# A change to a kernel

A Trainium2 kernel in Tile. Each change is traced through the code before it is run; then its result is given, and at the end why.

## The inputs

From the reference program:

~~~python
kernel_name = 'mk_conv_attn_hybrid_d2_conv_nhwc384_2615e8'
~~~

The reference program's inputs, by name, type and shape:

~~~text
x: float32 [4, 32, 32, 384]
L0_conv_w_q: float32 [384, 384]
L0_conv_b_q: float32 [384]
L0_conv_w_off0: float32 [3, 3, 64, 384]
L0_conv_b_off0: float32 [384]
L0_conv_ln_g: float32 [384]
L0_conv_ln_b: float32 [384]
L0_conv_w_offp: float32 [64, 2]
L0_conv_w_k: float32 [384, 384]
L0_conv_b_k: float32 [384]
L0_conv_w_v: float32 [384, 384]
L0_conv_b_v: float32 [384]
L0_conv_w_out: float32 [384, 384]
L0_conv_b_out: float32 [384]
L0_conv_rpe: float32 [63, 63, 6]
L1_attn_qkv_w: float32 [384, 1152]
L1_attn_qkv_b: float32 [1152]
L1_attn_proj_w: float32 [384, 384]
L1_attn_proj_b: float32 [384]
L1_attn_lambda_k1: float32 [12, 32]
L1_attn_lambda_v1: float32 [12, 32]
L1_attn_lambda_k2: float32 [12, 32]
L1_attn_lambda_v2: float32 [12, 32]
L1_ffn_gate_w: float32 [384, 4]
L1_ffn_gate_b: float32 [4]
L1_ffn_w1: float32 [4, 384, 1536]
L1_ffn_b1: float32 [4, 1536]
L1_ffn_w2: float32 [4, 1536, 384]
L1_ffn_b2: float32 [4, 384]
~~~

## The kernel

This version passes the check below. Parts that the changes do not touch are left out, as marked.

~~~python
import math
from contextlib import ExitStack
import numpy as np
import concourse.bass as bass
import concourse.tile as tile
from concourse import mybir
from concourse.masks import make_identity
from concourse._compat import with_exitstack
F32 = mybir.dt.float32
I32 = mybir.dt.int32
AF = mybir.ActivationFunctionType
ALU = mybir.AluOpType
AX = mybir.AxisListType
PSUM = bass.MemoryType.PSUM
DRAM = bass.MemoryType.DRAM
P = 128
B, HI, WI, NC = 4, 32, 32, 384
N = HI * WI
NB = N // P
CK = NC // P
G, GC = 6, 64
WP = WI + 2
NPIX = (HI + 1) * WP
R_IN = 25
U_LO = 46
U_N = 96
F_N = 64
WIN = 33
WROWS = 33
H1, D1 = 12, 32
E_N, HID = 4, 1536
HC = HID // P
CAP = N * B + 512
ROWS = E_N * CAP + 2048
PHASES = [(0, 512, 1), (1, 512, 4), (2, 512, 4), (3, 512, 4), (3, 256, 9)]
N_BLK = sum(p[2] for p in PHASES)
def bc(ap, axis, n):
    dims = [list(d) for d in ap.ap]
    dims.insert(axis, [0, n])
    return bass.AP(ap.tensor, ap.offset, dims)
# ... lines 41 to 49 left out
):
    nc = tc.nc
    ctx.enter_context(nc.allow_non_contiguous_dma(reason="images and small vectors"))
    dram = ctx.enter_context(tc.tile_pool(name="dram", bufs=1, space=DRAM))
    const = ctx.enter_context(tc.tile_pool(name="const", bufs=1))
# ... lines 55 to 57 left out
    ident = const.tile([P, P], F32, tag="ident", name="ident")
    make_identity(nc, ident)
    ones = const.tile([P, P], F32, tag="ones", name="ones")
    nc.vector.memset(ones, 1.0)
    BK, BV, BQ, BO = CK, 2 * CK, 3 * CK, 4 * CK
    B1 = BO + G
    NROW = B1 + E_N * HC
    cols = const.tile([P, NROW], F32, tag="cols", name="cols")
    ab_ctx = ExitStack()
    ab = ab_ctx.enter_context(tc.tile_pool(name="ab", bufs=1, side="right"))
    bw = [ab.tile([P, NB, G, 4], F32, tag=f"bw{b}", name=f"bw{b}") for b in range(B)]
    widx = [ab.tile([P, NB, G], I32, tag=f"widx{b}", name=f"widx{b}") for b in range(B)]
    q_d = [dram.tile([CK, P, N], F32, tag=f"q_d{b}", name=f"q_d{b}") for b in range(B)]
    k_d = [dram.tile([CK, P, N], F32, tag=f"k_d{b}", name=f"k_d{b}") for b in range(B)]
    v_d = [dram.tile([N, NC], F32, tag=f"v_d{b}", name=f"v_d{b}") for b in range(B)]
    img = [dram.tile([G * NPIX, 2 * GC], F32, tag=f"img{b}", name=f"img{b}") for b in range(B)]
    x1_d = [dram.tile([N, NC], F32, tag=f"x1_d{b}", name=f"x1_d{b}") for b in range(B)]
    table = dram.tile([G * F_N * U_N, WIN], F32, tag="table", name="table")
    tn_d = dram.tile([B * N, NC], F32, tag="tn_d", name="tn_d")
    tab_d = dram.tile([ROWS, 4], F32, tag="tab_d", name="tab_d")
    b1_d = dram.tile([E_N, P, HC], F32, tag="b1_d", name="b1_d")
    def row_bcast(dst, src):
        nc.scalar.dma_start(dst, bc(src, 0, P))
    def rstd_of(pool, var, eps, shape, name):
        a = pool.tile(shape, F32, tag="rs_a", name=f"{name}_a")
        nc.vector.tensor_scalar(a, var, eps, None, ALU.add)
        r = pool.tile(shape, F32, tag="rs_r", name=f"{name}_r")
        nc.scalar.activation(r, a, AF.Sqrt)
        nc.vector.reciprocal(r, r)
        t = pool.tile(shape, F32, tag="rs_t", name=f"{name}_t")
        nc.vector.tensor_tensor(t, r, r, ALU.mult)
        nc.vector.tensor_tensor(t, t, a, ALU.mult)
        nc.vector.tensor_scalar(t, t, -0.5, 1.5, ALU.mult, ALU.add)
        nc.vector.tensor_tensor(r, r, t, ALU.mult)
        return r
    with tc.tile_pool(name="a_w", bufs=1) as aw, tc.tile_pool(name="a_1", bufs=1) as a1, tc.tile_pool(
        name="a_2", bufs=2
    ) as a2, tc.tile_pool(name="a_s", bufs=2) as asm, tc.tile_pool(
        name="a_mm", bufs=4, space=PSUM
    ) as pmm, tc.tile_pool(name="a_tr", bufs=2, space=PSUM) as ptr, tc.tile_pool(
        name="a_st", bufs=2, space=PSUM
    ) as pst:
        xin = []
        for b in range(B):
            t = a2.tile([P, NB, NC], F32, tag="xin", name=f"x{b}")
            nc.sync.dma_start(t, xs_in[b].rearrange("(k p) c -> p k c", p=P))
            xin.append(t)
        rows = aw.tile([NROW, P], F32, tag="rows", name="rows")
        for at, src, n in (
            (0, b_q, CK),
            (BK, b_k, CK),
            (BV, b_v, CK),
            (BQ, qkv_b[0:NC], CK),
        ):
# ... lines 112 to 117 left out
        pt = ptr.tile([P, 512], F32, tag="tr", name="pt_rows")
# ... lines 119 to 121 left out
        wq = aw.tile([P, CK, NC], F32, tag="wq", name="wq")
        nc.sync.dma_start(wq, w_q.rearrange("(a p) d -> p a d", p=P))
        wc = aw.tile([P, 9, CK, GC], F32, tag="wc", name="wc")
# ... lines 125 to 128 left out
        wk = aw.tile([P, CK, NC], F32, tag="wk", name="wk")
        nc.sync.dma_start(wk, w_k.rearrange("(a p) d -> p a d", p=P))
        wv = aw.tile([P, CK, NC], F32, tag="wv", name="wv")
        nc.sync.dma_start(wv, w_v.rearrange("(a p) d -> p a d", p=P))
        lng = aw.tile([P, NC], F32, tag="lng", name="lng")
        row_bcast(lng, ln_g)
        lnb = aw.tile([P, NC], F32, tag="lnb", name="lnb")
        row_bcast(lnb, ln_b)
        wp = aw.tile([P, GC, 2], F32, tag="wp", name="wp")
        row_bcast(wp.rearrange("p c t -> p (c t)"), w_offp.rearrange("c t -> (c t)"))
        ref = aw.tile([P, NB, 2], F32, tag="ref", name="ref")
        nc.scalar.dma_start(ref, c_ref)
        base = aw.tile([P, 2, G], F32, tag="base", name="base")
        nc.scalar.dma_start(base, c_base)
        up = aw.tile([R_IN, U_N], F32, tag="up", name="up")
        nc.gpsimd.dma_start(up, c_up)
        r_sb = aw.tile([R_IN, R_IN, G], F32, tag="r_sb", name="r_sb")
        nc.gpsimd.dma_start(r_sb, rpe[0:R_IN, 0:R_IN, :])
        pu = pmm.tile([P, 512], F32, tag="mm", name="pu")
# ... lines 148 to 150 left out
        u1 = aw.tile([U_N, G, R_IN], F32, tag="u1", name="u1")
# ... lines 152 to 154 left out
        uh = aw.tile([U_N, G, R_IN], F32, tag="uh", name="uh")
        nc.vector.tensor_scalar(uh, u1, 0.5, None, ALU.mult)
        u2 = aw.tile([U_N, G // 2, U_N, 2], F32, tag="u2", name="u2")
# ... lines 158 to 168 left out
        for g in range(G // 2):
            sh = aw.tile([P, U_N, WIN], F32, tag="sh", name=f"sh{g}")
            uf = u2[:, g].rearrange("u v h -> u (v h)")
            for j0 in range(0, WIN, 5):
                n = min(5, WIN - j0)
                pt = ptr.tile([P, 512], F32, tag="tr", name=f"pt_sh{g}_{j0}")
# ... lines 175 to 188 left out
        zero = aw.tile([G, GC], F32, tag="zero", name="zero")
        nc.gpsimd.memset(zero, 0.0)
        def image(b):
            return img[b].rearrange("(g y x) (e c) -> g y x e c", g=G, y=HI + 1, e=2)
# ... lines 193 to 200 left out
        def transposed(dst, src, name):
            for c in range(CK):
                pt = ptr.tile([P, 512], F32, tag="tr", name=f"pt_{name}_{c}")
                for k in range(4):
                    nc.tensor.transpose(
                        pt[:, k * P : (k + 1) * P], src[:, k, c * P : (c + 1) * P], ident
                    )
                nc.scalar.copy(dst[:, c, :], pt)
        def front(b):
            xt = xin[b]
            inv = 1.0 / (N * (NC // 32))
            def group_mean(src, name):
                ps = pst.tile([P, 512], F32, tag="st", name=f"ps_{name}")
                for k in range(NB):
                    r0 = 32 * (k % 4)
                    nc.tensor.matmul(
                        ps[r0 : r0 + 32, :NC], ones[:, :32], src(k), start=(k < 4), stop=(k >= 4)
                    )
                m = asm.tile([P, 32], F32, tag="gm", name=name)
# ... lines 220 to 222 left out
                ps = pst.tile([P, 512], F32, tag="st", name=f"ps2_{name}")
                nc.tensor.matmul(ps[:, :32], ones, m, start=True, stop=True)
                nc.vector.tensor_scalar(m, ps[:, :32], inv / 32.0, None, ALU.mult)
                return m
            def by_group(t):
                return t.rearrange("p k (g c) -> p k g c", c=12)
            def of_group(m):
                return bc(bc(m[:, :], 1, NB), 3, 12)
            m = group_mean(lambda k: xt[:, k, :], f"gmean{b}")
            yield
            xn = a1.tile([P, NB, NC], F32, tag="xn", name=f"xn{b}")
            nc.vector.tensor_tensor(by_group(xn), by_group(xt), of_group(m), ALU.subtract)
            sq = []
            for f in range(2):
                t = a2.tile([P, NB // 2, NC], F32, tag="half", bufs=1, name=f"sq{b}_{f}")
                nc.scalar.activation(t, xn[:, 4 * f : 4 * f + 4, :], AF.Square)
                sq.append(t)
            yield
            va = group_mean(lambda k: sq[k // 4][:, k % 4, :], f"gvar{b}")
            r = rstd_of(asm, va, 1e-5, [P, 32], f"grstd{b}")
            nc.vector.tensor_tensor(by_group(xn), by_group(xn), of_group(r), ALU.mult)
            yield
            xnT = a1.tile([P, CK, N], F32, tag="T", name=f"xnT{b}")
            for k0 in range(0, NB, 4):
                transposed(xnT[:, :, k0 * P : (k0 + 4) * P], xn[:, k0 : k0 + 4, :], f"xn{b}_{k0}")
            yield
            qpad = a1.tile([P, CK, WP, WP], F32, tag="qpad", name=f"qpad{b}")
            nc.gpsimd.memset(qpad, 0.0)
            for c in range(CK):
                for f in range(2):
                    ps = pmm.tile([P, 512], F32, tag="mm", name=f"psq{b}_{c}_{f}")
# ... lines 254 to 267 left out
                    qt = a2.tile([P, 512], F32, tag="kt", name=f"qt{b}_{c}_{f}")
                    nc.scalar.activation(qt, ps, AF.Identity, bias=cols[:, c : c + 1])
                    nc.sync.dma_start(q_d[b][c][:, f * 512 : (f + 1) * 512], qt)
                yield
            iv = image(b).rearrange("g y x e c -> y x e g c")
            for k in range(NB):
                for r4 in range(4):
                    for e in range(2):
                        nc.sync.dma_start(
                            iv[1 + 4 * k + r4 - e, 1 : WP - 1, e, :, :],
                            xn[32 * r4 : 32 * r4 + 32, k, :].rearrange("p (g c) -> p g c", c=GC),
                        )
            yield
            o = a1.tile([P, NB, NC], F32, tag="o", name=f"o{b}")
            oh = o.rearrange("p (f j) c -> p j f c", f=2)
            for c in range(CK):
                ps = [pmm.tile([P, 512], F32, tag="mm", name=f"pso{b}_{c}_{s}") for s in range(2)]
                for t in range(9):
                    dy, dx = divmod(t, 3)
                    for s in range(2):
                        half = slice(s * GC, (s + 1) * GC)
                        for f in range(2):
                            nc.tensor.matmul(
                                ps[s][f * GC : (f + 1) * GC, :],
                                wc[half, t, c, :],
                                qpad[half, c, 16 * f + dy : 16 * f + dy + 16, dx : dx + WI],
                                start=(t == 0),
                                stop=(t == 8),
                            )
                yield
                for s in range(2):
                    at = BO + 2 * c + s
                    oT = a2.tile([P, 512], F32, tag="oT", name=f"oT{b}_{c}_{s}")
                    nc.scalar.activation(oT, ps[s], AF.Identity, bias=cols[:, at : at + 1])
                    pt = ptr.tile([P, 512], F32, tag="tr", name=f"pt_o{b}_{c}_{s}")
                    for j in range(4):
                        nc.tensor.transpose(
                            pt[:, j * P : (j + 1) * P], oT[:, j * P : (j + 1) * P], ident
                        )
                    c0 = c * P + s * GC
                    nc.scalar.copy(
                        oh[:, :, :, c0 : c0 + GC], pt.rearrange("p (j f c) -> p j f c", j=4, f=2)
                    )
                yield
            mv = asm.tile([P, NB, 2], F32, tag="mv", name=f"omv{b}")
            for k in range(NB):
                st = asm.tile([P, 6], F32, tag="bn", name=f"obn{b}_{k}")
# ... lines 315 to 317 left out
        def tail(b):
            o, mv = normed[b]
            r = rstd_of(asm, mv[:, :, 1], 0.001, [P, NB], f"orstd{b}")
            mr = asm.tile([P, NB], F32, tag="mr", name=f"omr{b}")
# ... lines 322 to 328 left out
            nc.scalar.activation(o, o, AF.Gelu)
            yield
            off = asm.tile([P, NB, G, 2], F32, tag="off", name=f"off{b}")
            for t in range(2):
                for f in range(2):
                    blocks = slice(4 * f, 4 * f + 4)
                    pr = a2.tile([P, NB // 2, NC], F32, tag="half", bufs=1, name=f"pr{b}_{t}_{f}")
                    nc.vector.tensor_tensor(
# ... lines 337 to 343 left out
                    )
            yield
            nc.scalar.activation(off, off, AF.Tanh)
            pos = asm.tile([P, NB, G, 2], F32, tag="pos", name=f"pos{b}")
            nc.vector.tensor_scalar(pos, off, HI / 2.0, None, ALU.mult)
            nc.vector.tensor_tensor(pos, pos, bc(ref[:, :, :], 2, G), ALU.add)
            def floor(dst, src, name):
                i = asm.tile([P, NB, G, 2], I32, tag="fl_i", name=f"{name}_i")
                nc.vector.tensor_copy(i, src)
                nc.vector.tensor_copy(dst, i)
                gt = asm.tile([P, NB, G, 2], F32, tag="fl_g", name=f"{name}_g")
                nc.vector.tensor_tensor(gt, dst, src, ALU.is_gt)
                nc.vector.tensor_tensor(dst, dst, gt, ALU.subtract)
            w = asm.tile([P, NB, G, 2], F32, tag="w", name=f"w{b}")
            nc.vector.tensor_scalar(w, pos, 0.5, None, ALU.add)
            fl = asm.tile([P, NB, G, 2], F32, tag="fl", name=f"fl{b}")
# ... lines 360 to 363 left out
            w1_ = asm.tile([P, NB, G, 2], F32, tag="w1", name=f"w1{b}")
            nc.vector.tensor_scalar(w1_, w, -1.0, 1.0, ALU.mult, ALU.add)
            w4 = asm.tile([P, NB, G, 2, 2], F32, tag="w4", name=f"w4{b}")
            for s_ in range(2):
                for e in range(2):
                    nc.vector.tensor_tensor(
                        w4[:, :, :, s_, e], (w if s_ else w1_)[:, :, :, 0], (w if e else w1_)[:, :, :, 1],
                        ALU.mult,
                    )
            ad = asm.tile([P, NB, G], F32, tag="ad", name=f"ad{b}")
# ... lines 374 to 377 left out
            pidx = asm.tile([P, NB, G], I32, tag="pidx", name=f"pidx{b}")
            nc.vector.tensor_copy(pidx, ad)
            s = asm.tile([P, NB, G, 2], F32, tag="s", name=f"s{b}")
            nc.vector.tensor_scalar(s, pos, -1.0, 1.0, ALU.mult, ALU.add)
            nc.vector.tensor_scalar(s, s, float(-U_LO), float(F_N - 1 - U_LO), ALU.max, ALU.min)
            fs = asm.tile([P, NB, G, 2], F32, tag="fs", name=f"fs{b}")
# ... lines 384 to 394 left out
            for f in range(2):
                xs = a2.tile([P, NB // 2, NC], F32, tag="xs", name=f"xs{b}_{f}")
                for k4 in range(4):
                    k = 4 * f + k4
                    ga = a2.tile([P, G, 2, 2 * GC], F32, tag="ga", name=f"ga{b}_{k}")
                    for g in range(G):
                        nc.gpsimd.indirect_dma_start(
                            out=ga[:, g].rearrange("p s c -> p (s c)"),
                            out_offset=None,
# ... lines 404 to 412 left out
                    d = a2.tile([P, G, 2 * GC], F32, tag="d", name=f"d{b}_{k}")
                    nc.vector.tensor_tensor(d, ga[:, :, 0, :], ga[:, :, 1, :], ALU.add)
                    xk = xs[:, k4, :].rearrange("p (g c) -> p g c", c=GC)
                    nc.vector.tensor_tensor(xk, d[:, :, :GC], d[:, :, GC:], ALU.add)
                    yield
                xsT = a2.tile([P, CK, 512], F32, tag="xsT", name=f"xsT{b}_{f}")
                transposed(xsT, xs, f"xs{b}_{f}")
                for c in range(CK):
                    ps = pmm.tile([P, 512], F32, tag="mm", name=f"psk{b}_{c}_{f}")
# ... lines 422 to 429 left out
                    kt = a2.tile([P, 512], F32, tag="kt", name=f"kt{b}_{c}_{f}")
                    nc.scalar.activation(
                        kt, ps, AF.Identity, scale=GC**-0.5, bias=cols[:, BK + c : BK + c + 1]
                    )
                    nc.sync.dma_start(k_d[b][c][:, f * 512 : (f + 1) * 512], kt)
                for k4 in range(4):
                    k = 4 * f + k4
                    ps = pmm.tile([P, 512], F32, tag="mm", name=f"psv{b}_{k}")
# ... lines 438 to 445 left out
                    vt = a2.tile([P, NC], F32, tag="vt", name=f"vt{b}_{k}")
                    nc.scalar.copy(vt, ps[:, :NC])
                    nc.sync.dma_start(v_d[b][k * P : (k + 1) * P, :], vt)
                yield
        normed = {}
        for b in range(B + 1):
            ahead = front(b) if b < B else iter(())
            behind = tail(b - 1) if b > 0 else iter(())
            left = True
            while left:
                left = False
                for part in (ahead, ahead, behind):
                    left = next(part, part) is not part or left
    with tc.tile_pool(name="b_w", bufs=1) as bwp, tc.tile_pool(name="b_qkv", bufs=2) as bq, tc.tile_pool(
        name="b_win", bufs=4
    ) as bwin, tc.tile_pool(name="b_t", bufs=3) as bt, tc.tile_pool(name="b_o", bufs=3) as bo_, tc.tile_pool(
        name="b_s", bufs=6
    ) as bS, tc.tile_pool(name="b_m", bufs=2) as bm, tc.tile_pool(name="b_ao", bufs=1) as bao, tc.tile_pool(
        name="b_y", bufs=3
    ) as by, tc.tile_pool(name="b_ps", bufs=1, space=PSUM) as bps:
        wo = bwp.tile([P, CK, NC], F32, tag="wo", name="wo")
        nc.scalar.dma_start(wo, w_out.rearrange("(a p) d -> p a d", p=P))
        bo = bwp.tile([P, NC], F32, tag="bo", name="bo")
        row_bcast(bo, b_out)
        va = []
        for par in range(2):
            t = bwp.tile([P, NB, P], F32, tag=f"va{par}", name=f"va{par}")
            r0 = (1 - par) * GC
            nc.gpsimd.memset(t[:, :, r0 : r0 + GC], 1.0)
            va.append(t)
        table_ap = table[:, :]
        blank = bwp.tile([P, ROWS // P, 4], F32, tag="blank", name="blank")
        nc.gpsimd.memset(blank, 0.0)
        nc.gpsimd.memset(blank[:, :, 1], float(2 * B * N))
        nc.sync.dma_start(tab_d.rearrange("(p k) c -> p k c", p=P), blank)
        nc.sync.dma_start(
            b1_d.rearrange("e p a -> p e a"), cols[:, B1:NROW].rearrange("p (e a) -> p e a", e=E_N)
        )
        units = [(b, h) for b in range(B) for h in range(G)]
        ao = {}
        heads = {}
        ready = {}
        def load_v(u):
            b, h = u
            r0 = (h % 2) * GC
            nc.sync.dma_start(
                va[h % 2][:, :, r0 : r0 + GC],
                v_d[b][:, h * GC : (h + 1) * GC].rearrange("(k p) c -> p k c", p=P),
            )
        def lerp(u):
            b, h = u
            c, r0 = h // 2, (h % 2) * GC
            q = bq.tile([P, N], F32, tag="q", name=f"q{b}_{h}")
            k = bq.tile([P, NB // 2, P], F32, tag="k", name=f"k{b}_{h}")
            ks = k_d[b][c][r0 : r0 + GC, :].rearrange("p (a e j) -> p a e j", e=2, j=P)
            for e in range(2):
                half = slice(e * GC, (e + 1) * GC)
                nc.sync.dma_start(q[half, :], q_d[b][c][r0 : r0 + GC, :])
                nc.sync.dma_start(k[half], ks[:, :, e, :])
            S = []
            m = None
            for kp in range(NB // 2):
                ts, os_ = [], []
                for e in range(2):
                    nb = 2 * kp + e
                    win = bwin.tile([P, WROWS * WIN], F32, tag="win", name=f"win{b}_{h}_{nb}")
                    nc.gpsimd.indirect_dma_start(
                        out=win,
                        out_offset=None,
# ... lines 515 to 518 left out
                    t = bt.tile([P, HI, WIN], F32, tag="t", name=f"t{b}_{h}_{nb}")
# ... lines 520 to 522 left out
                    o = bo_.tile([P, HI, WI], F32, tag="o", name=f"o{b}_{h}_{nb}")
                    nc.scalar.activation(o, t[:, :, 0:WI], AF.Copy, scale=wt[2])
                    ts.append(t)
                    os_.append(o.rearrange("p y x -> p (y x)"))
                ps = [
                    bps.tile([P, N], F32, tag=f"s{e}", name=f"ps{b}_{h}_{2 * kp + e}") for e in range(2)
                ]
                for f in range(2):
                    cols_ = slice(f * 512, (f + 1) * 512)
                    for e in range(2):
                        half = slice(e * GC, (e + 1) * GC)
                        nc.tensor.matmul(
                            ps[e][:, cols_], k[half, kp, :], q[half, cols_], start=True, stop=False
                        )
                for e in range(2):
                    for f in range(2):
                        cols_ = slice(f * 512, (f + 1) * 512)
                        nc.tensor.matmul(ps[e][:, cols_], ident, os_[e][:, cols_], start=False, stop=True)
                st = bS.tile([P, 2, N], F32, tag="S", name=f"S{b}_{h}_{kp}")
                for e in range(2):
                    nc.vector.scalar_tensor_tensor(
                        st[:, e, :].rearrange("p (y x) -> p y x", x=WI),
                        ts[e][:, :, 1:WIN],
                        bw[b][:, 2 * kp + e, h, 3:4],
                        ps[e].rearrange("p (y x) -> p y x", x=WI),
                        ALU.mult,
                        ALU.add,
                    )
                S.append(st)
                if kp == 1:
                    m = bm.tile([P, 2, N], F32, tag="m", name=f"m{b}_{h}")
                    nc.vector.tensor_tensor(m, S[0], S[1], ALU.max)
                elif kp > 1:
                    nc.vector.tensor_tensor(m, m, S[kp], ALU.max)
                if kp == NB // 2 - 1:
                    nc.vector.tensor_tensor(m[:, 0, :], m[:, 0, :], m[:, 1, :], ALU.max)
                    ready[u] = S, m
                yield
        def spread(ps, col):
            for j in range(NB):
                a = col[:, j : j + 1]
                nc.tensor.matmul(
                    ps[:, j * P : (j + 1) * P],
                    bass.AP(a.tensor, a.offset, [list(a.ap[0]), [0, P]]),
                    ident,
                    start=True,
                    stop=True,
                )
        def highest(u):
            b, h = u
            m = ready[u][1]
            pm = bps.tile([P, NB, P], F32, tag="x", name=f"pm{b}_{h}")
            for j in range(NB):
                nc.tensor.transpose(pm[:, j, :], m[:, 0, j * P : (j + 1) * P], ident)
            nm = bm.tile([P, NB], F32, tag="nm", name=f"nm{b}_{h}")
            nc.vector.tensor_reduce(nm, pm, AX.X, ALU.max, negate=True)
            return nm
        later = []
        def one_later():
            if later:
                later.pop(0)()
        def soft(u, nm):
            b, h = u
            S, _ = ready.pop(u)
            pb = bps.tile([P, N], F32, tag="x", name=f"pb{b}_{h}")
            spread(pb, nm)
            pbs = bm.tile([P, N], F32, tag="pbs", bufs=1, name=f"pbs{b}_{h}")
            nc.scalar.copy(pbs, pb)
            yield
            po = [bps.tile([P, 512], F32, tag=f"o{f}", name=f"po{b}_{h}_{f}") for f in range(2)]
            for kp in range(NB // 2):
                nc.vector.tensor_tensor(S[kp], S[kp], bc((pbs if kp else pb)[:, :], 1, 2), ALU.add)
                nc.scalar.activation(S[kp], S[kp], AF.Exp)
                for e in range(2):
                    for f in range(2):
                        nc.tensor.matmul(
                            po[f],
                            va[h % 2][:, 2 * kp + e, :],
                            S[kp][:, e, f * 512 : (f + 1) * 512],
                            start=(kp == 0 and e == 0),
                            stop=(kp == NB // 2 - 1 and e == 1),
                        )
                if kp == NB // 2 - 1:
                    av = by.tile([P, N], F32, tag="av", bufs=2, name=f"av{b}_{h}")
                    for f in range(2):
                        nc.scalar.copy(av[:, f * 512 : (f + 1) * 512], po[f])
                    outputs(u, av)
                yield
        def outputs(u, av):
            b, h = u
            r0 = (h % 2) * GC
            def scaled():
                pr = bps.tile([P, NB, P], F32, tag="x", name=f"pr{b}_{h}")
                for j in range(NB):
                    nc.tensor.transpose(pr[:, j, :], av[:, j * P : (j + 1) * P], ident)
                ri = bm.tile([P, NB], F32, tag="ri", name=f"ri{b}_{h}")
                nc.vector.reciprocal(ri, pr[:, :, GC - r0])
                if h % 2 == 0:
                    heads[b] = bao.tile([P, NB, P], F32, tag="at", name=f"at{b}_{h}")
                nc.vector.tensor_tensor(
                    heads[b][:, :, r0 : r0 + GC], pr[:, :, r0 : r0 + GC], bc(ri[:, :], 2, GC), ALU.mult
                )
            def turned():
                if h == 1:
                    ao[b] = bao.tile([P, CK, N], F32, tag="ao", name=f"ao{b}")
                at = heads[b]
                pi = bps.tile([P, N], F32, tag="x", name=f"pi{b}_{h}")
                for j in range(NB):
                    nc.tensor.transpose(pi[:, j * P : (j + 1) * P], at[:, j, :], ident)
                at_ = BV + h // 2
                nc.scalar.activation(
                    ao[b][:, h // 2, :], pi, AF.Identity, bias=cols[:, at_ : at_ + 1]
                )
            def projected(j):
                py = bps.tile([P, 2, 512], F32, tag="x", name=f"y{b}_{j}")
                rows_ = slice(2 * j * P, (2 * j + 2) * P)
                xk = by.tile([P, 2, NC], F32, tag="xk", bufs=2, name=f"xk{b}_{j}")
                nc.sync.dma_start(xk, xs_in[b, rows_, :].rearrange("(k p) c -> p k c", p=P))
                nc.gpsimd.tensor_tensor(xk, xk, bc(bo[:, :], 1, 2), ALU.add)
                for i in range(2):
                    k = 2 * j + i
# ... lines 644 to 651 left out
                nc.vector.tensor_tensor(xk, py[:, :, :NC], xk, ALU.add)
                nc.sync.dma_start(x1_d[b][rows_, :].rearrange("(k p) c -> p k c", p=P), xk)
            later.append(scaled)
            if h % 2:
                later.append(turned)
            if h == G - 1:
                for j in range(NB // 2):
                    later.append(lambda j=j: projected(j))
        load_v(units[0])
        load_v(units[1])
        gens = {}
        def scores(i):
            if i < len(units):
                if i not in gens:
                    gens[i] = lerp(units[i])
                next(gens[i], None)
        for _ in range(NB // 2):
            scores(0)
        scores(1)
        nm = highest(units[0])
        for i, u in enumerate(units):
            part = soft(u, nm)
            next(part)
            scores(i + 1)
            for kp in range(NB // 2 - 1):
                next(part)
                one_later()
                if kp < 2:
                    scores(i + 1)
                    one_later()
            if i + 1 < len(units):
                scores(i + 2)
                nm = highest(units[i + 1])
            next(part)
            if i + 2 < len(units):
                load_v(units[i + 2])
        while later:
            one_later()
    ab_ctx.close()
    xpool = ctx.enter_context(tc.tile_pool(name="x", bufs=1))
    xb = []
    for b in range(B):
        t = xpool.tile([P, NB, NC], F32, tag=f"x{b}", name=f"xr{b}")
        nc.sync.dma_start(t, x1_d[b].rearrange("(k p) c -> p k c", p=P))
        xb.append(t)
    cw_ctx = ExitStack()
    cw = cw_ctx.enter_context(tc.tile_pool(name="c_w", bufs=1))
    qkvw = cw.tile([P, CK, 3 * NC], F32, tag="qkvw", name="qkvw")
    nc.scalar.dma_start(qkvw, qkv_w.rearrange("(a p) d -> p a d", p=P))
    projw = cw.tile([P, CK, NC], F32, tag="projw", name="projw")
    nc.scalar.dma_start(projw, proj_w.rearrange("(a p) d -> p a d", p=P))
    bkv = cw.tile([P, 2 * NC], F32, tag="bkv", name="bkv")
    row_bcast(bkv, qkv_b[NC : 3 * NC])
    bproj = cw.tile([P, NC], F32, tag="bproj", name="bproj")
    row_bcast(bproj, proj_b)
    gm = cw.tile([P, CK, P], F32, tag="gm", name="gm")
    nc.scalar.dma_start(gm, bc(c_gauss, 1, CK))
    lam = []
    for n, (lk, lv) in enumerate(((lam_k1, lam_v1), (lam_k2, lam_v2))):
        lt = []
        for src in (lk, lv):
            t = cw.tile([P, CK, D1], F32, tag=f"lam{len(lt)}", name=f"lam{n}_{len(lt)}")
            for c in range(CK):
                nc.scalar.dma_start(t[:, c, :], bc(src[4 * c : 4 * c + 4, :], 1, D1))
            lt.append(t)
        nc.vector.tensor_tensor(lt[0], lt[0], lt[1], ALU.mult)
        s = cw.tile([P, CK], F32, tag=f"lams{n}", name=f"lams{n}")
        nc.vector.tensor_reduce(s, lt[0], AX.X, ALU.add)
        nc.scalar.activation(s, s, AF.Exp)
        lam.append(s)
    lf = cw.tile([P, CK], F32, tag="lf", name="lf")
    nc.vector.tensor_tensor(lf, lam[0], lam[1], ALU.subtract)
# ... lines 724 to 727 left out
    dw0 = ctx.enter_context(tc.tile_pool(name="d_w0", bufs=1, side="right"))
    ds0 = ctx.enter_context(tc.tile_pool(name="d_s0", bufs=1, side="right"))
    rt = ctx.enter_context(tc.tile_pool(name="rt", bufs=1, side="right"))
    tri = rt.tile([P, P], F32, tag="tri", name="tri")
    nc.gpsimd.affine_select(
        tri, ones, pattern=[[1, P]], compare_op=ALU.is_gt, fill=0.0, base=0, channel_multiplier=-1
    )
    gw = rt.tile([P, CK, E_N], F32, tag="gw", name="gw")
    nc.scalar.dma_start(gw, gate_w.rearrange("(a p) e -> p a e", p=P))
    gb = rt.tile([P, E_N], F32, tag="gb", name="gb")
    row_bcast(gb, gate_b)
    ent = [rt.tile([P, NB, 2, 4], F32, tag=f"ent{b}", name=f"ent{b}") for b in range(B)]
    tok = rt.tile([P, NB], I32, tag="tok", name="tok")
    nc.gpsimd.iota(tok, pattern=[[P, NB]], base=0, channel_multiplier=1)
    for b in range(B):
        for s_ in range(2):
# ... lines 744 to 746 left out
    run = rt.tile([P, E_N], F32, tag="run", name="run")
    at = rt.tile([P, E_N], F32, tag="at", name="at")
    for e in range(E_N):
        nc.gpsimd.memset(run[:, e : e + 1], float(e * CAP))
        nc.gpsimd.memset(at[:, e : e + 1], float(e * CAP))
    num = rt.tile([1, 16], F32, tag="num", name="num")
    num_i = rt.tile([1, 16], I32, tag="num_i", name="num_i")
    nc.gpsimd.iota(num_i, pattern=[[1, 16]], base=0, channel_multiplier=0)
    nc.vector.tensor_copy(num, num_i)
    btab = rt.tile([1, N_BLK, 2], I32, tag="btab", name="btab")
    def apart(group, i_, reason):
        tc.declare_no_dep(i_.ins, group=group, reason=reason)
        tc.add_to_no_dep_group(group, i_.ins)
    blocks = [(b, size) for b, size, n in PHASES for _ in range(n)]
    SP = [mybir.EngineType.SP]
    def fetch(i, pool, small):
# ... lines 763 to 772 left out
        en = small.tile([P, 4, 4], F32, tag="en", name=f"en{i}")
        nc.sync.dma_start(
            en[:, : size // P, :], tab_d[bass.DynSlice(r, size), :].rearrange("(p k) c -> p k c", p=P)
        )
        ei = small.tile([P, 4, 2], I32, tag="ei", name=f"ei{i}")
        nc.vector.tensor_copy(ei[:, : size // P], en[:, : size // P, 0:2])
        xr = small.tile([P, 4, NC], F32, tag="xr", name=f"xr{i}")
        for k in range(size // P):
            nc.gpsimd.indirect_dma_start(
                out=xr[:, k, :],
                out_offset=None,
# ... lines 784 to 786 left out
        t1 = pool.tile([P, CK, HID], F32, tag="w1", name=f"w1_{i}")
        nc.sync.dma_start(
            t1, w1[bass.DynSlice(e, 1)].rearrange("o (a p) d -> p (o a) d", p=P)
        )
        t2 = pool.tile([P, HC, NC], F32, tag="w2", name=f"w2_{i}")
        nc.sync.dma_start(
            t2, w2[bass.DynSlice(e, 1)].rearrange("o (a p) d -> p (o a) d", p=P)
        )
        c1_ = small.tile([P, HC], F32, tag="b1c", name=f"b1c{i}")
        nc.sync.dma_start(c1_, b1_d[bass.DynSlice(e, 1)].rearrange("o p a -> (o p) a"))
        r2 = small.tile([P, NC], F32, tag="b2r", name=f"b2r{i}")
        nc.sync.dma_start(r2, bc(b2[bass.DynSlice(e, 1)].rearrange("o c -> (o c)"), 0, P))
        return dict(size=size, en=en, ei=ei, xr=xr, w1=t1, w2=t2, b1=c1_, b2=r2)
    def turn(d, i, pool, dtr):
        d["xT"] = xT = pool.tile([P, CK, 512], F32, tag="dxT", name=f"d_xT{i}")
        for c in range(CK):
            pt = dtr.tile([P, 512], F32, tag="tr", name=f"e_tr{i}_{c}")
            for k in range(d["size"] // P):
                nc.tensor.transpose(
                    pt[:, k * P : (k + 1) * P], d["xr"][:, k, c * P : (c + 1) * P], ident
                )
            nc.vector.tensor_copy(xT[:, c, : d["size"]], pt[:, : d["size"]])
    def layer_norm(pool, small, b, name):
        mv = small.tile([P, NB, 2], F32, tag="mv", name=f"{name}mv{b}")
        for k in range(NB):
            st = small.tile([P, 6], F32, tag="bn", name=f"{name}bn{b}_{k}")
# ... lines 813 to 815 left out
        for k in range(NB):
            t = pool.tile([P, NC], F32, tag="ln", name=f"{name}{b}_{k}")
            nc.vector.tensor_scalar(
                t, xb[b][:, k, :], mv[:, k, 0:1], r[:, k : k + 1], ALU.subtract, ALU.mult
            )
            yield k, t
    with tc.tile_pool(name="c_1", bufs=1) as c1, tc.tile_pool(name="c_2", bufs=2) as c2, tc.tile_pool(
        name="c_s", bufs=2
    ) as cs, tc.tile_pool(name="c_mm", bufs=4, space=PSUM) as cmm, tc.tile_pool(
        name="c_tr", bufs=2, space=PSUM
    ) as ctr, tc.tile_pool(name="c_a", bufs=1, space=PSUM) as ca, tc.tile_pool(
        name="c_g", bufs=1, space=PSUM
    ) as cg:
        def gate(b):
            nc.sync.dma_start(out_t[b].rearrange("(k p) c -> p k c", p=P), xb[b])
            tn = c1.tile([P, NB, NC], F32, tag="tn", name=f"tn{b}")
            pg = cg.tile([P, 3, NB, E_N], F32, tag="g", name=f"pg{b}")
            mv = cs.tile([P, NB, 2], F32, tag="mv", name=f"d_lnmv{b}")
            for k in range(NB):
                st = cs.tile([P, 6], F32, tag="bn", name=f"d_lnbn{b}_{k}")
# ... lines 836 to 838 left out
            for k in range(NB):
# ... lines 840 to 842 left out
                pt = ctr.tile([P, CK, P], F32, tag="tr", name=f"d_tr{b}_{k}")
                for c in range(CK):
                    nc.tensor.transpose(pt[:, c, :], tn[:, k, c * P : (c + 1) * P], ident)
                tT = c2.tile([P, CK, P], F32, tag="tT", name=f"d_tT{b}_{k}")
                nc.scalar.copy(tT, pt)
                for c in range(CK):
                    nc.tensor.matmul(
                        pg[:, 0, k, :], tT[:, c, :], gw[:, c, :], start=(c == 0), stop=(c == CK - 1)
                    )
                yield
            nc.sync.dma_start(tn_d[b * N : (b + 1) * N, :].rearrange("(k p) c -> p k c", p=P), tn)
            sc = cs.tile([P, NB, E_N], F32, tag="sc", name=f"sc{b}")
            nc.vector.tensor_tensor(sc, pg[:, 0], bc(gb[:, :], 1, NB), ALU.add)
            mx = cs.tile([P, NB], F32, tag="mx", name=f"mx{b}")
# ... lines 857 to 862 left out
            cnt = cs.tile([P, NB, E_N], F32, tag="cnt", name=f"cnt{b}")
            gt = cs.tile([P, NB], F32, tag="gt", name=f"gt{b}")
            for e in range(E_N):
                first = True
                for j in range(E_N):
                    if j == e:
                        continue
                    dst = cnt[:, :, e] if first else gt
                    nc.vector.tensor_tensor(
                        dst, sc[:, :, j], sc[:, :, e], ALU.is_ge if j < e else ALU.is_gt
                    )
                    if not first:
                        nc.vector.tensor_tensor(cnt[:, :, e], cnt[:, :, e], gt, ALU.add)
                    first = False
            yield
            nc.vector.tensor_scalar(cnt, cnt, 1.5, None, ALU.is_lt)
            nc.vector.tensor_tensor(sc, sc, cnt, ALU.mult)
# ... lines 880 to 882 left out
            nc.vector.tensor_tensor(sc, sc, bc(mx[:, :], 2, E_N), ALU.mult)
            yield
            nc.tensor.matmul(pg[:, 1], tri, cnt, start=True, stop=True)
            nc.tensor.matmul(pg[:, 2], ones, cnt, start=True, stop=True)
            pre = cs.tile([P, NB, E_N], F32, tag="pre", name=f"pre{b}")
            nc.vector.tensor_copy(pre[:, 0, :], run)
# ... lines 889 to 891 left out
            nc.vector.tensor_tensor(pre, pre, pg[:, 1], ALU.add)
            yield
            sel = cs.tile([P, 2, NB, E_N], F32, tag="sel", name=f"sel{b}")
            nc.vector.memset(sel[:, 1, :, 0], 0.0)
# ... lines 896 to 901 left out
            for s_ in range(2):
                t = cs.tile([P, NB, E_N], F32, tag="selt", name=f"selt{b}_{s_}")
                nc.vector.tensor_tensor(t, sel[:, s_], pre, ALU.mult)
                sl = cs.tile([P, NB], F32, tag="sl", name=f"sl{b}_{s_}")
                nc.vector.tensor_reduce(sl, t, AX.X, ALU.add)
                si = cs.tile([P, NB], I32, tag=f"si{s_}", name=f"si{b}_{s_}")
                nc.vector.tensor_copy(si, sl)
                slots.append(si)
                t = cs.tile([P, NB, E_N], F32, tag="selt", name=f"selw{b}_{s_}")
                nc.vector.tensor_tensor(t, sel[:, s_], sc, ALU.mult)
                nc.vector.tensor_reduce(ent[b][:, :, s_, 2], t, AX.X, ALU.add)
            yield
            for k in range(NB):
                for s_ in range(2):
                    i_ = nc.gpsimd.indirect_dma_start(
                        out=tab_d[:, :],
                        out_offset=bass.IndirectOffsetOnAxis(ap=slots[s_][:, k : k + 1], axis=0),
                        in_=ent[b][:, k, s_, :],
                        in_offset=None,
                    )
                    apart("entries", i_, "each entry has a row of its own")
            yield
            i0 = 0
            for ph, size, n in PHASES:
                if ph == b:
                    last = i0 + n == N_BLK
                    s1 = lambda w, nm: cs.tile([1, w], F32, tag=f"r_{nm}", name=f"r_{nm}{i0}")
                    a = s1(E_N, "a")
                    nc.vector.tensor_tensor(a, run[0:1, :], at[0:1, :], ALU.subtract)
                    nc.vector.tensor_scalar(
                        a, a, float(size - 1 if last else 0), 1.0 / size, ALU.add, ALU.mult
                    )
                    ai = cs.tile([1, E_N], I32, tag="r_ai", name=f"r_ai{i0}")
# ... lines 935 to 973 left out
        def lin(b):
            xT = c1.tile([P, CK, N], F32, tag="xT", name=f"c_xT{b}")
            for k, t in layer_norm(c2, cs, b, "c_ln"):
                pt = ctr.tile([P, CK, P], F32, tag="tr", name=f"c_tr{b}_{k}")
# ... lines 978 to 982 left out
            fm = c1.tile([P, NB, 2 * NC], F32, tag="fm", name=f"fm{b}")
            for k in range(NB):
                kv = c2.tile([P, 2 * NC], F32, tag="kv", name=f"kv{b}_{k}")
                for n in range(2):
                    ps = cmm.tile([P, 512], F32, tag="mm", name=f"c_kv{b}_{k}_{n}")
# ... lines 988 to 998 left out
                ex = c2.tile([P, 2 * NC], F32, tag="ex", name=f"ex{b}_{k}")
# ... lines 1000 to 1003 left out
            qT = c1.tile([P, CK, N], F32, tag="qT", name=f"c_qT{b}")
            for c in range(CK):
                for f in range(2):
                    ps = cmm.tile([P, 512], F32, tag="mm", name=f"c_q{b}_{c}_{f}")
# ... lines 1008 to 1024 left out
            pa = ca.tile([P, CK, P], F32, tag="a", name=f"pa{b}")
# ... lines 1026 to 1034 left out
            am = c2.tile([P, CK, P], F32, tag="am", name=f"am{b}")
            nc.vector.tensor_tensor(am, pa, gm, ALU.mult)
            oT = c1.tile([P, CK, N], F32, tag="xT", name=f"c_oT{b}")
            for c in range(CK):
                for f in range(2):
                    ps = cmm.tile([P, 512], F32, tag="mm", name=f"c_o{b}_{c}_{f}")
# ... lines 1041 to 1045 left out
            for k in range(NB):
                ps = cmm.tile([P, 512], F32, tag="mm", name=f"c_y{b}_{k}")
# ... lines 1048 to 1055 left out
                y = c2.tile([P, NC], F32, tag="y", name=f"c_ysb{b}_{k}")
                nc.vector.tensor_tensor(y, ps[:, :NC], bproj, ALU.add)
                nc.vector.tensor_tensor(xb[b][:, k, :], xb[b][:, k, :], y, ALU.add)
        def drain(*parts):
            left = True
            while left:
                left = False
                for part in parts:
                    left = next(part, part) is not part or left
# ... lines 1065 to 1073 left out
    with tc.tile_pool(name="d_w1", bufs=1) as dw1, tc.tile_pool(name="d_s1", bufs=1) as ds1, tc.tile_pool(
        name="d_2", bufs=2
    ) as d2p, tc.tile_pool(
        name="d_h", bufs=3
    ) as dh, tc.tile_pool(
        name="d_ph", bufs=2, space=PSUM
    ) as dph, tc.tile_pool(name="d_tr", bufs=2, space=PSUM) as dtr, tc.tile_pool(
        name="d_acc", bufs=1, space=PSUM
    ) as dacc:
        def hidden(d, hc):
            n = d["size"]
            ph = dph.tile([P, 512], F32, tag="ph", name="ph")
# ... lines 1086 to 1093 left out
            h = dh.tile([P, 512], F32, tag="h", name="h")
# ... lines 1095 to 1099 left out
        for i in range(N_BLK):
            nxt = None
            for hc in range(HC):
# ... lines 1103 to 1111 left out
                if hc == 0:
                    acc = [
                        dacc.tile([P, 512], F32, tag=f"acc{s}", name=f"acc{s}_{i}") for s in range(nk)
# ... lines 1115 to 1123 left out
                if hc == 6:
                    cur["rows"] = rows = d2p.tile([P, 4, NC], F32, tag="rows", name=f"rows{i}")
# ... lines 1126 to 1152 left out
_INS = [
# ... lines 1154 to 1168 left out
        for row, weight in ((k, 0.5 if odd else 1.0), (k + 1, 0.5 if odd else 0.0)):
# ... lines 1170 to 1177 left out
def kernel(**inputs):
# ... lines 1179 to 1183 left out
    for name, value in given.items():
        a = np.ascontiguousarray(value)
        arrays[f"in_{name}"] = a
        args.append(
            nc.dram_tensor(f"in_{name}", a.shape, mybir.dt.from_np(a.dtype), kind="ExternalInput").ap()
        )
    args.append(nc.dram_tensor("out_0", (B, HI, WI, NC), F32, kind="ExternalOutput").ap())
# ... lines 1191 to 1195 left out
~~~

## The check

Each version is built for the chip and then run in the instruction-level simulator with its race detector on. The run must end, and the outputs must be finite and agree with the reference within bounds. A version can fail by a data race, a semaphore race, a deadlock, NaN or inf, wrong values, a read of memory that it has not written, or a refusal by the build. The simulator fills memory that was never written with NaN and refuses most reads of bytes that still belong to an earlier tile. Tile gives a tile its slot at its first write; tiles of one tag take their slots in the order in which the code first writes them, while other ready work may be reordered; a deadlock over slots is found when the kernel is built. The race detector takes semaphore waits and drains, with what follows from them, as order. Queue order serves between TensorE's matmuls and transposes, except in the row-tile case below; on another engine it does not order a compute instruction's write after an earlier compute instruction's read, whatever the distance. It also counts as data races, when nothing orders them, two engines on one PSUM bank and 32-partition quadrant, reads included; two matmuls from different row tiles of one tiling mode into one bank and quadrant; and two Pool instructions in which different Q7 cores both read or both write the same 16 partitions, the cores being counted from each operand's start partition. A wait on an engine's compute instruction covers its earlier compute instructions. Most reads of SBUF or PSUM bytes last written under another tensor's name are refused, padding included.

## Change 1, to the kernel above

~~~diff
--- before.py
+++ after.py
@@ -485,6 +485,7 @@
         ao = {}
         heads = {}
         ready = {}
+        HALF = [slice(e * GC, (e + 1) * GC) for e in range(2)]
         def load_v(u):
             b, h = u
             r0 = (h % 2) * GC
@@ -496,12 +497,11 @@
             b, h = u
             c, r0 = h // 2, (h % 2) * GC
             q = bq.tile([P, N], F32, tag="q", name=f"q{b}_{h}")
-            k = bq.tile([P, NB // 2, P], F32, tag="k", name=f"k{b}_{h}")
-            ks = k_d[b][c][r0 : r0 + GC, :].rearrange("p (a e j) -> p a e j", e=2, j=P)
+            k = bq.tile([P, NB, GC], F32, tag="k", name=f"k{b}_{h}")
+            ks = k_d[b][c][r0 : r0 + GC, :].rearrange("p (a e j) -> p a e j", e=2, j=GC)
             for e in range(2):
-                half = slice(e * GC, (e + 1) * GC)
-                nc.sync.dma_start(q[half, :], q_d[b][c][r0 : r0 + GC, :])
-                nc.sync.dma_start(k[half], ks[:, :, e, :])
+                nc.sync.dma_start(q[HALF[e], :], q_d[b][c][r0 : r0 + GC, :])
+                nc.sync.dma_start(k[HALF[e]], ks[:, :, 1 - e, :])
             S = []
             m = None
             for kp in range(NB // 2):
@@ -527,17 +527,20 @@
                 ps = [
                     bps.tile([P, N], F32, tag=f"s{e}", name=f"ps{b}_{h}_{2 * kp + e}") for e in range(2)
                 ]
-                for f in range(2):
-                    cols_ = slice(f * 512, (f + 1) * 512)
-                    for e in range(2):
-                        half = slice(e * GC, (e + 1) * GC)
-                        nc.tensor.matmul(
-                            ps[e][:, cols_], k[half, kp, :], q[half, cols_], start=True, stop=False
-                        )
-                for e in range(2):
+                for step in range(2):
+                    e, d = 1 - step, step
                     for f in range(2):
                         cols_ = slice(f * 512, (f + 1) * 512)
-                        nc.tensor.matmul(ps[e][:, cols_], ident, os_[e][:, cols_], start=False, stop=True)
+                        for r in range(2):
+                            nc.tensor.matmul(
+                                ps[e][HALF[1 - r], cols_], k[HALF[r], 2 * kp + e, :], q[HALF[r], cols_],
+                                start=(step == 0), stop=(step == 1),
+                            )
+                        for r in range(2):
+                            nc.tensor.matmul(
+                                ps[d][HALF[r], cols_], ident[HALF[r], HALF[r]], os_[d][HALF[r], cols_],
+                                start=(step == 0), stop=(step == 1),
+                            )
                 st = bS.tile([P, 2, N], F32, tag="S", name=f"S{b}_{h}_{kp}")
                 for e in range(2):
                     nc.vector.scalar_tensor_tensor(
~~~

### Trace

1. The diff, hunk by hunk.
- Hunk 1: adds `HALF = [0:64, 64:128]`, Python slices only.
- Hunk 2: tile `k` (pool `b_qkv`, tag "k", bufs 2) goes from [128, 4, 128] to [128, 8, 64]. `ks` is cut with j=64, so a=8. Half e of `k` is loaded from `ks[:, :, 1 - e, :]`. The `q` loads are unchanged.
- Hunk 3: the score and bias matmuls into `ps[0]` and `ps[1]` (PSUM tags s0, s1, [128, 1024] fp32, two banks each) become 64-row by 64-column tiles, in two steps.

2. Shapes and loads. `k` is 8·64·4 = 2048 bytes per partition, against 4·128·4 = 2048 before. `k_d[b][c][r0:r0+64, :]` is [64, 1024], and 8·2·64 = 1024. `ks[:, :, 1-e, :]` is [64, 8, 64] and matches `k[HALF[e]]`. Both halves are written whole by the two `nc.sync.dma_start` lines, under the name `k{b}_{h}`, before any matmul reads them. DRAM runs are 256 bytes, and each DMA engine gets a few dozen descriptors. Nothing is read unwritten.

3. Which keys sit where? The key token index is a·128 + e'·64 + j.
- `k[HALF[0], a, :]` holds tokens a·128+64 to a·128+127 (e' = 1).
- `k[HALF[1], a, :]` holds tokens a·128 to a·128+63 (e' = 0).
The output partitions are `HALF[1 - r]`.
- r=0: tokens 64..127 of block 2kp+e go to partitions 64..127.
- r=1: tokens 0..63 go to partitions 0..63.
So partition p holds token p of block nb = 2kp+e, as before. For kp=0, a is 0 or 1. For kp=2, a is 4 or 5. For kp=3, a is 6 or 7, within 8. Both halves of `q` hold the same head rows, so `q[HALF[r], cols_]` pairs correctly with either half of `k`.

4. The bias matmul. `ident[HALF[r], HALF[r]]` is a 64×64 identity starting at partition 64r, and `os_[d][HALF[r], cols_]` starts at the same partition. The product copies `os_[d]` rows into `ps[d][HALF[r], cols_]`. `os_` is filled in the `for e in range(2)` loop above, before these lines. Lines 515 to 518 and 520 to 522 are left out, but the write `nc.scalar.activation(o, t[:, :, 0:WI], ...)` is printed.

5. Legality. Operands are fp32 in SBUF and outputs are fp32 in PSUM. K=64, M=64, N=512, so each output is one 2 KiB bank. The Trainium skill, "TensorE: Matmul & The Clock Gate", states that the row position comes from where the operands start in SBUF and the column position from where the output starts in PSUM, at 0/32/64/96. Score tiles are (row 0, col 64) and (row 64, col 0). Bias tiles are (0, 0) and (64, 64). All four are allowed positions.

6. One kp by hand. Banks are s0a, s0b, s1a, s1b, with a for f=0 and b for f=1. "lo" is partitions 0..63 and "hi" is 64..127.
Step 0 (e=1, d=0, start=True):
- M1: s1a hi, row 0, score
- M2: s1a lo, row 64, score
- M3: s0a lo, row 0, bias
- M4: s0a hi, row 64, bias
- M5 to M8: the same on s1b and s0b.
Step 1 (e=0, d=1, start=False, stop=True):
- M9: s0a hi, row 0, score
- M10: s0a lo, row 64, score
- M11: s1a lo, row 0, bias
- M12: s1a hi, row 64, bias
- M13 to M16: the same on s0b and s1b.

7. Accumulation bits: does one start clear another group's bits? The Trainium skill, "PSUM — Partial Sum Buffer", states that a starting matmul clears its bank only on the quadrants it writes. M1 clears quadrants 2 and 3 of s1a, and M2 clears quadrants 0 and 1. Each bank-half gets exactly one start and one accumulate over all 512 columns: s1a hi has M1 then M12, and s0a lo has M3 then M10. The sum is score plus bias in each, so the values are right if the pairs run in order.

8. Row tiles within one step. M1 and M2 are different row tiles in one bank, but in quadrants {2,3} and {0,1}. M3 and M4 are likewise disjoint. The check counts a shared bank and quadrant, so these pairs are clear.

9. Row tiles across steps: is each accumulating pair from one row tile?
- s1a hi: M1 from row 0, M12 from row 64.
- s1a lo: M2 from row 64, M11 from row 0.
- s0a lo: M3 from row 0, M10 from row 64.
- s0a hi: M4 from row 64, M9 from row 0.
Every pair crosses row tiles. The score maps row r to `HALF[1 - r]`, while the bias maps row r to `HALF[r]`. All sixteen matmuls are 64×64, so they are one tiling mode, writing one bank and quadrant.

10. What ordered the old pair? The old score matmul was a 64-row tile, and the bias matmul used the full `ident`, K=128. That is another tiling mode, which the row-tile rule does not cover. The two old row tiles wrote separate tiles, `ps[0]` and `ps[1]`. The change removes both protections.

11. Does anything order M4 and M9? Between them in code order on TensorE are only M5 to M8, all matmuls. No drain or explicit wait is written. Under Tile, two TensorE instructions get queue order only, and the check does not accept queue order across row tiles. The same PSUM page also states that different row tiles cannot use one bank at once and that software must synchronise them.
Could a data wait on another engine carry the order? M9 reads `k` and `q`, which DMAs wrote before M1. Its target `ps[0]` was already claimed at M3 and M4. The DMAs' own waits cover only matmuls of earlier units. M11 and M12 read `os_[1]`, written by ScalarE from `t`, and that chain does not depend on this kp's M1 or M2. The readers `scalar_tensor_tensor` come after M16. No semaphore path runs from M4 to M9, so the pair is unordered.

12. First occurrence. `for _ in range(NB // 2): scores(0)` runs unit (0, 0), kp=0. M9 into `ps0_0_0` bank a, partitions 64..127, meets M4. Every later kp, through unit (3, 5) at kp=3, repeats the pattern.

13. Remaining places. Reuse of s0 and s1 at the next kp waits on the VectorE reads, which wait on M16, so cross-kp pairs are ordered through semaphores. Tag s1 is now first written before s0. Both slots are freed by the previous kp's two VectorE reads, which need nothing later, so no slot cycle forms. The PSUM total is unchanged.

14. Weighing. Indices, shapes, flags and space all hold, and the arithmetic matches the old version. The one fault is in steps 9 to 11: two matmuls from row tiles 0 and 64 of the same 64×64 mode write one bank and quadrant with only queue order between them. This is present on every schedule, from the first head. The build is expected to succeed, and the race detector is expected to report a PSUM data race in `lerp` at the first step-1 matmul.

Verdict before the run: it fails with a data race (chance of passing: 10 in 100).

### Result

The version failed with a data race.

~~~text
PsumBankConflict: PSUM bank conflict (core 0): PE WRITE(ps0_0_0_3589) and the earlier PE WRITE(ps0_0_0_3589) both use PSUM bank 0, partitions 64-95, and nothing orders them: the earlier instruction is PE instruction #1136 and engine PE is only synchronized with PE instructions through #1133. PSUM collision: two Tensor Engine matmuls from different row tiles (stationary operands at SBUF partitions 64 and 0, tiling mode 64x64) write the same PSUM bank quadrant (partitions 64-127 and 64-127) without ordering. The PE array runs different row tiles of one tiling mode concurrently; on trn2 this is NRT error 1004 (PSUM_COLLISION) at 4 or more fp32 columns per matmul and silently wrong sums at 1-2 columns.
Prior Instruction I-3594 :  PE Matmult out=[dt.float32@ps0_0_0_3589_set+65536:[[1024, 64], [1, 512]]] in=[dt.float32@o0_0_0_3578_set+65536:[[1024, 64], [1, 512]], dt.float32@ident_60_set+8256:[[128, 64], [1, 64]]] start_tensor_calc=True stop_tensor_calc=False tile_size=(64, 64) tile_position=(64, 64) 
Current Instruction I-3599 :  PE Matmult out=[dt.float32@ps0_0_0_3589_set+65536:[[1024, 64], [1, 512]]] in=[dt.float32@q0_0_3565_set:[[1024, 64], [1, 512]], dt.float32@k0_0_3566_set:[[512, 64], [1, 64]]] start_tensor_calc=False stop_tensor_calc=True tile_size=(64, 64) tile_position=(0, 64) 
~~~

## Trying a fix

Step 9 found it: the message's earlier matmul reads `ident` at partition 64, its current one reads `k` and `q` from partition 0, and both write `ps0_0_0` on partitions 64-127. Score must take the bias's row tile; bias cannot move, because `os_` rows keep their partitions.

~~~diff
--- before.py
+++ after.py
@@ -502,5 +502,5 @@
             for e in range(2):
                 nc.sync.dma_start(q[HALF[e], :], q_d[b][c][r0 : r0 + GC, :])
-                nc.sync.dma_start(k[HALF[e]], ks[:, :, 1 - e, :])
+                nc.sync.dma_start(k[HALF[e]], ks[:, :, e, :])
             S = []
             m = None
@@ -534,5 +534,5 @@
                         for r in range(2):
                             nc.tensor.matmul(
-                                ps[e][HALF[1 - r], cols_], k[HALF[r], 2 * kp + e, :], q[HALF[r], cols_],
+                                ps[e][HALF[r], cols_], k[HALF[r], 2 * kp + e, :], q[HALF[r], cols_],
                                 start=(step == 0), stop=(step == 1),
                             )
~~~

Score and bias now both use tiles (0, 0) and (64, 64), so each bank half has one starting and one accumulating matmul from one row tile, where queue order serves. Half 0 of `k` holds tokens 0 to 63 and writes partitions 0 to 63, so values hold. Sizes and flags stay. The remaining risk is a hidden conflict around slot reuse of `s0` and `s1`; the VectorE reads should order it, so passing is likely. Chance of passing: 91 in 100.

The patched version passed the check.

The run confirms that the patched version is free of this race in the simulator; it was not run on a chip. The patch cures the fault but gives up the crossed score tiles (0, 64) and (64, 0), and with them the swapped halves of `k`. "Score must take the bias's row tile" is too strong: a semaphore path between the two steps would also order the pairs and keep the crossing.

## Why change 1 failed

Two matmuls from different row tiles of one tiling mode that write one PSUM bank and quadrant need an order beyond TensorE's queue; the check's text states it. Before the change, the full 128-row `ident` put the second write in another mode.

On a chip, the Trainium skill, "PSUM — Partial Sum Buffer", calls such writes an error. Its vendor quote covers a whole bank, which the repair still shares across quadrants.

The trace in hindsight. The forecast was right. Steps 9 and 11 decided it, and step 12 named the reported pair.

Step 13 is false in "the VectorE reads, which wait on M16". The last write to `ps[0]` is M14, and only the `ps[1]` read needs M16. The cross-kp order still holds.

Step 11's claim that the `os_[1]` chain does not depend on M1 or M2 rested partly on left-out lines. The message names only M4 and M9; it does not show whether the other crossed pairs are ordered.

The patched version keeps the bias tiles, the flags and the shape of `k`, which supports steps 2, 4 and 7 for the simulator. It drops the crossed score tiles, so its pass does not test the crossed mapping of step 3.

To carry over. When matmuls run as row tiles, list for each PSUM bank and quadrant the row tile of every matmul that writes it. If two row tiles of one tiling mode appear, look for a semaphore wait or a drain that orders them, because TensorE queue order does not count there.
